# A change to a kernel

A Trainium2 kernel in raw Bass. Each change is traced through the code before it is run; then its result is given, and at the end why.

## The inputs

From the reference program:

~~~python
kernel_name = 'mk_cond_seq_d1_seqx_r2_a3c5b6'
~~~

The reference program's inputs, by name, type and shape:

~~~text
x: float32 [2, 2048, 576]
cond_1152: float32 [2, 576]
L0_cond_w_mod: float32 [576, 3456]
L0_cond_b_mod: float32 [3456]
L0_cond_w_qkv: float32 [576, 1728]
L0_cond_b_qkv: float32 [1728]
L0_cond_g_q: float32 [36]
L0_cond_g_k: float32 [36]
L0_cond_w_proj: float32 [576, 576]
L0_cond_b_proj: float32 [576]
L0_cond_w1: float32 [576, 2304]
L0_cond_b1: float32 [2304]
L0_cond_w2: float32 [2304, 576]
L0_cond_b2: float32 [576]
~~~

## The kernel

This version passes the check below. Parts that the changes do not touch are left out, as marked.

~~~python
import concourse.bass as bass
import numpy as np
from concourse import mybir
from collections import namedtuple
from contextlib import ExitStack
F32 = mybir.dt.float32
F16 = mybir.dt.float16
F32R = mybir.dt.float32r
BF16 = mybir.dt.bfloat16
I32 = mybir.dt.int32
ALU = mybir.AluOpType
ACT = mybir.ActivationFunctionType
AX = mybir.AxisListType
B, N, H = 2, 2048, 576
NH = 16
HD = H // NH
MLP = 4 * H
EPS = 1e-6
P = 128
KF = H // P
KT = H - KF * P
KC = KF + 1
CH = 512
TPC = CH // P
NCH = N // CH
NT = N // P
GH = 4
NG = NH // GH
GW = GH * HD
QK = 2 * GH
RW = HD + 1
HP = P // 2
# ... lines 33 to 36 left out
WS = 64.0
STEPS = NT // 2
# ... lines 39 to 53 stand in the diff
    shape[axis] = n
    return v.broadcast_to(shape)
class Start:
    AHEAD = 2
    SLICED = KC + 1
    COLS = 3 * GW
    def __init__(self, nc, ctx, keep, place, ps, wq, xhi, x, c, w_mod, b_mod, w_qkv, b_qkv, g_q, g_k, b2, gates_dram):
        sb = lambda n, s, d, at: place("st_" + n, s, d, at)
        sem = lambda n: ctx.enter_context(nc.semaphore("st_" + n))
# ... lines 63 to 69 left out
        self.rows = (sb("rows_first", [P, KC * P], F32, 103168), sb("rows_rest", [P, KC * P], F32, 207104))
# ... lines 71 to 124 left out
    def store_gates(self, sp):
        sp.wait_ge(self.gates_ready, 2)
        rows = self.gates_dram.rearrange("(b v n) -> b v n", b=B, v=3)
        for v, q, part in ((0, 0, 0), (1, 96, 0), (2, 96, 1)):
# ... lines 129 to 138 left out
        for p0, k, src in ((0, KF, tail), (KT, KF, tail), (0, KC, tail), (KT, KC, bias)):
            sp.dma_start(st[p0:p0 + KT, k, :, :], src).then_inc(self.landed[g], 16)
    def load_words(self, sp, n):
        g = self.AHEAD + n
        tail, bias = self.of_group(self.w_qkv[KF * P:H, :], g), self.of_group(bcast(self.b_qkv, 0, KT), g)
        part = lambda i, p0, p1: self.word[n][i][p0:p1, :].rearrange("p (t n) -> p t n", t=3)
        for k in range(KF):
            sp.dma_start(part(k, 0, P), self.of_group(self.w_qkv[k * P:(k + 1) * P, :], g)).then_inc(self.w_loaded, 16)
        for p0, i, src in ((0, KF, tail), (KT, KF, tail), (0, KC, tail), (KT, KC, bias)):
# ... lines 148 to 174 left out
    def rows_of(self, pe, s):
# ... lines 176 to 178 left out
        for k in range(KC):
# ... lines 180 to 183 left out
            rows = P if k < KF else KT + 1
# ... lines 185 to 189 left out
    def take_rows(self, act, s):
        n, rows = 32 * (2, 4)[s], self.rows[s]
# ... lines 192 to 206 left out
        for v, add in ((0, 0.0), (1, 1.0)):
# ... lines 208 to 250 left out
    def slice_at(self, G, u, late=0):
        return (G, u - 1 - late) if G in (0, 1) and isinstance(u, int) and 1 <= u - late <= self.SLICED else None
# ... lines 253 to 278 left out
    def low_word(self, dve, n, i):
        cols, word, wq = self.group_cols(self.AHEAD + n), self.word[n][i], self.wq
        dve.wait_ge(self.w_high, n * self.SLICED + i + 1)
        if i < KF:
            last = self.lower(wq[:, KF + i, cols], word, wq[:, i, cols])
        elif i == KF:
            last = self.lower(wq[KT:P, 8, cols], word[KT:P], self.word_hi[n][KT:P])
        else:
            last = self.lower(wq[96:97, 9, cols], word[96:97], self.word_hi[n][96:97])
        last.then_inc(self.w_low, 1)
# ... lines 289 to 298 left out
def attention_mlp(nc, keep, place, x, c, w_mod, b_mod, w_qkv, b_qkv, g_q, g_k, b2, sums_dram, den_dram, rden_dram, mods_dram, out, halves,
                  w_proj, b_proj, w1, b1, w2, gates_dram):
    with ExitStack() as ctx:
        sem = lambda n: ctx.enter_context(nc.semaphore("at_" + n))
        xf = x.rearrange("b n h -> (b n) h")
        GROUPS = B * NG
        TILES = (GROUPS - 1) * NT
# ... lines 306 to 314 left out
        sb = lambda n, s, d, at: place("at_" + n, s, d, at)
# ... lines 316 to 318 left out
        qk_even = sb("qk_even", [P, QK, N], F16, 75520)
        v32 = sb("v32", [P, 2 * NT, GH, RW], F32, 108288)
        qk_odd = sb("qk_odd", [P, QK, N], F16, 127232)
        stk = sb("stk", [P, 2, TPC, QK, P], F16, 127232)
        sq = sb("sq", [P, TPC, 2 * GW], F32, 143616)
        xc = sb("xc", [P, 2, TPC, QK, HD], F32, 148224)
        p = sb("p", [P, NP, 2 * CH], F32, 160000)
# ... lines 326 to 336 stand in the diff
        nmv = sb("nmv", [P, NT, 2], F32, 209664)
        nrstd = sb("nrstd", [P, 2, NT], F32, 209792)
        tssq = sb("tssq", [P, 2, QK], F32, 209920)
        diag = sb("diag", [P, P], F16, 209984)
# ... lines 341 to 347 left out
        ps = ctx.enter_context(nc.psum_tensor("at_ps", [P, 8, 512], F32))
        mm_bank = lambda i: ps[:, i, :]
        acc = ps[:, 4:6, :].rearrange("p a n -> p (a n)")
        row_bank = lambda G: ps[:, 7 if G else 5, :]
        tile_pair = ps[:, 6:8, :].rearrange("p a n -> p (a n)")
        def tile_bank(X, c0, c1):
            return tile_pair[:, bass.ds((X % 2) * CH + c0, c1 - c0)]
# ... lines 355 to 358 left out
        sq_ready, ssq_ready, msq_ready, hrstd_ready = sem("sq"), sem("ssq"), sem("msq"), sem("hrstd")
# ... lines 360 to 368 stand in the diff
        n_rows, n_hole, n_scaled, n_hat, n_hi, n_lo, n_turned = (
            sem("n_" + n) for n in ("rows", "hole", "scaled", "hat", "hi", "lo", "turned"))
        w_loaded, w_high, w_low, w_stored = sem("w_loaded"), sem("w_high"), sem("w_low"), sem("w_stored")
        SLICED = NG
# ... lines 373 to 381 left out
        rest = Mlp(nc, ctx, keep, place, ps, ends, x, sums_dram, den_dram, rden_dram, out, halves, b1, gates_dram)
        hole, hole_later = [qkT[(HATS_IN + 1) % 2], qkT[HATS_IN % 2], qkT[HATS_IN % 2]], [start.later[HATS_IN % 2], start.later[1 - HATS_IN % 2], start.later[1 - HATS_IN % 2]]
        hat_hi, hat_lo = ([t[:, e, HOLE:N] for t in hole] for e in range(2))
        hat_rows = [[t[:, e:e + 2, at:at + HALF] for t, e, at in zip(hole_later, es, (HOLE // 2, c, HOLE // 2))] for es, c in (((2, 4, 2), 0), ((4, 4, 4), HALF))]
        scale_row, shift_row = hat_rows
        halved = lambda ap: ap.rearrange("p (a n) -> p a n", a=2)
# ... lines 388 to 410 stand in the diff
            k, phase = divmod(u - 1, 3)
# ... lines 412 to 418 left out
        def _(sp):
            def load_x(t):
                if t >= 2:
                    sp.wait_ge(y_ready, t - 1)
                sp.dma_start(xin[:, (t % 2) * TPC:(t % 2 + 1) * TPC, :],
                             xf[t * CH:(t + 1) * CH, :].rearrange("(i p) n -> p i n", p=P)).then_inc(x_loaded[t % 2], 16)
# ... lines 425 to 450 left out
            sp.wait_ge(start.gates_stored, 16 * 3 * B)
            for stored, tiles in zip(tq_stored, STORED):
                sp.wait_ge(stored, 16 * tiles)
            def store_sums(G, u):
                U = G * UNITS + u
# ... lines 456 to 465 stand in the diff
            def load_hat(r):
                sp.wait_ge(n_lo, r + 1)
                sp.dma_start(xy[:, 0:H], xf[N + r * P:N + r * P + P, :]).then_inc(n_loaded, 16)
            def unit(G, u):
# ... lines 470 to 473 left out
                if G in HAT_GROUPS and u == 0:
                    sp.wait_ge(scores_ready, G * UNITS * STEPS)
# ... lines 476 to 478 left out
                if G == HATS_IN and u == LATE_FROM:
                    sp.wait_ge(scores_ready, (G * UNITS + UNITS // 2) * STEPS)
# ... lines 481 to 507 left out
                if 0 <= i < SLICES:
                    src, half, r0, cols = slices[i]
# ... lines 510 to 521 left out
                if r is not None:
# ... lines 523 to 525 left out
                    for part, whole in ((hat_hi, xhi), (hat_lo, xlo)):
                        sp.dma_start_transpose(whole[:, :, r * P:(r + 1) * P], part[hat_in(G, u)[2]]).then_inc(n_turned, 16)
# ... lines 528 to 530 left out
            store_sums(GROUPS - 1, UNITS - 1)
            sp.wait_ge(oT_stored, OS * (GROUPS * UNITS + OT))
            rest.sync(sp)
        @block.gpsimd
        def _(pool):
            def head(Hh):
                part, h, a = (Hh // GH) % 2, Hh % GH, Hh % 2
# ... lines 538 to 562 stand in the diff
                    pool.tensor_tensor(tssq[:, 1, :], tssq[:, 0, :], keep.head_eps[:, 0:QK], ALU.add).then_inc(t_msq, 1)
                pool.wait_ge(t_msq, X + 1)
                pool.tensor_tensor(tssq[:, 1, :], tssq[:, 1, :], keep.power[:, 0:QK], ALU.pow).then_inc(t_rstd, 1)
            def rstd_of(t):
                pool.wait_ge(mv_ready, t + 1)
                pool.tensor_tensor(rstd[:, 0, :], mv[:, :, 1], keep.eps[:, 0:TPC], ALU.add).then_inc(var_ready, 1)
                pool.wait_ge(var_ready, t + 1)
                pool.tensor_tensor(rstd[:, 1, :], rstd[:, 0, :], keep.power[:, 0:TPC], ALU.pow).then_inc(rstd_ready, 1)
            def power(m):
                t, i0, i1 = PARTS[m][0:3]
                cols = slice(i0 * QK, i1 * QK)
                if m < SINGLES_FROM:
                    pool.wait_ge(ssq_ready, m + 1)
                    pool.tensor_tensor(ssq[:, t % 2, 1, cols], ssq[:, t % 2, 0, cols], keep.head_eps[:, cols], ALU.add).then_inc(msq_ready, 1)
# ... lines 577 to 592 left out
            for k in range(KC):
                pool.wait_ge(aff_ready, k + 1)
                pool.tensor_copy(xhi[:, k, 0:CH], aff[:, k % 2, :]).then_inc(xhi_ready, 1)
# ... lines 596 to 605 left out
            pool.memset(v32[:, :, :, HD:RW], 1.0).then_inc(start.ones_ready, 1)
            power(1)
            pool.wait_ge(start.low, 2)
# ... lines 609 to 634 stand in the diff
                    pool.wait_ge(n_var, 1)
                    pool.tensor_tensor(nrstd[:, 1, :], nrstd[:, 0, :], keep.power[:, 0:NT], ALU.pow).then_inc(n_rstd, 1)
                if (G in HAT_GROUPS and u == 0) or (G == HATS_IN and u == LATE_FROM):
                    n = 2 if G > HATS_IN else int(u == LATE_FROM)
                    pool.wait_ge(n_rows, 16 * (1, 3, 4)[n])
# ... lines 640 to 645 stand in the diff
                    rest.gpsimd_early(pool, u)
            rest.gpsimd(pool)
        @block.scalar
        def _(act):
            def tile_high(X):
                act.wait_ge(t_yg, X + 1)
                act.wait_ge(t_stored, 16 * X + 16)
                act.copy(tstk[:, :, 1:1 + HD], txc[:, :, :]).then_inc(t_high, 1)
            def tile_high_again():
                act.copy(tstk[:, 0:GH, 1 + 2 * HD:SW], txc[:, 0:GH, :])
                act.copy(tstk[:, GH:QK, 1 + HD:1 + 2 * HD], txc[:, GH:QK, :]).then_inc(t_high, 1)
            def tile_v(X, row):
# ... lines 658 to 663 stand in the diff
                act.activation(txc[:, :, :].rearrange("p e d -> p (e d)"), tile_bank(X, 0, 2 * GW), ACT.Square).then_inc(t_sq, 1)
            def hat_high(n, r):
                act.wait_ge(n_hat, r + 1)
                act.wait_ge(n_turned, 32 * r + 32)
                act.copy(hat_hi[n][:, 0:H], xy[:, 0:H])
                act.copy(hat_hi[n][:, H:KC * P], xy[:, KF * P:H]).then_inc(n_hi, 1)
            def word_high(i):
                act.wait_ge(w_loaded, 16 * i + 16)
                act.wait_ge(w_stored, 32 * i + 32)
                act.activation(word_hi, word, ACT.Copy, scale=WS).then_inc(w_high, 1)
            def unit(G, u, sliced=False):
                U = G * UNITS + u
                at_end = isinstance(u, int) and u == UNITS - 1
                first = isinstance(u, int) and U == 0
                X = U + 1
                tail, fresh = G < GROUPS - 1, G < GROUPS - 2 or (G == GROUPS - 2 and not at_end)
                row = (G % 2) * NT if at_end else ((G + 1) % 2) * NT + u + 1
                for s in range(STEPS):
# ... lines 682 to 695 stand in the diff
                    if fresh and s == (4 if at_end else 2):
                        tile_v(X, row)
                    if fresh and s == 4:
                        tile_square(X)
                    if hat_in(G, u):
                        phase, r, area = hat_in(G, u)
                        if phase == 0 and s == 5:
# ... lines 703 to 711 stand in the diff
            def affine(t, k):
# ... lines 713 to 720 left out
                if t:
                    act.wait_ge(aff_ready, n + 1)
                    act.copy(xhi[:, k, t * CH:(t + 1) * CH], aff[:, n % 2, :]).then_inc(xhi_ready, 1)
# ... lines 724 to 738 left out
            def high(m):
# ... lines 740 to 745 left out
                part, heads = stk[:, t % 2, i0:i1, :, :], xc[:, t % 2, i0:i1, :, :]
# ... lines 747 to 804 left out
            tile_v(0, NT)
# ... lines 806 to 808 left out
            for G in range(GROUPS):
# ... lines 810 to 815 stand in the diff
            def tile_sum(X):
                dve.wait_ge(t_sq, X + 1)
                nc.vector.tensor_reduce(tssq[:, 0, :], txc[:, :, :], AX.X, ALU.add).then_inc(t_ssq, 1)
# ... lines 819 to 828 left out
            def tile_low(X):
                dve.wait_ge(t_high, 2 * X + 2)
                for e, at in ((0, 1 + HD), (GH, 1 + 2 * HD)):
                    last = nc.vector.tensor_tensor(tstk[:, e:e + GH, at:at + HD], txc[:, e:e + GH, :], tstk[:, e:e + GH, 1:1 + HD], ALU.subtract)
                last.then_inc(t_low, 1)
# ... lines 834 to 856 stand in the diff
                    return 2 * (u - half)
                if isinstance(u, int) and s in (0, 1) and half < G * UNITS + u <= UNITS:
                    return 2 * (G * UNITS + u - half) - 1
                return None
            def hat_scaled(n, r):
# ... lines 862 to 864 left out
                dve.wait_ge(n_loaded, 16 * (NT + r + 1))
                nc.vector.scalar_tensor_tensor(out=halved(xy[:, 0:H]), in0=halved(xy[:, 0:H]), scalar=nmv[:, r, 0:1], in1=scale_row[n],
                                               op0=ALU.subtract, op1=ALU.mult).then_inc(n_scaled, 1)
            def hat_shifted(n, r):
                dve.wait_ge(n_scaled, r + 1)
                nc.vector.scalar_tensor_tensor(out=halved(xy[:, 0:H]), in0=halved(xy[:, 0:H]), scalar=nrstd[:, 1, r:r + 1], in1=shift_row[n],
                                               op0=ALU.mult, op1=ALU.add).then_inc(n_hat, 1)
            def hat_lower(n, r):
                dve.wait_ge(n_hi, r + 1)
                nc.vector.tensor_tensor(hat_lo[n][:, 0:H], xy[:, 0:H], hat_hi[n][:, 0:H], ALU.subtract).then_inc(n_lo, 1)
            def unit(G, u, sliced=False):
                U = G * UNITS + u
                at_end = isinstance(u, int) and u == UNITS - 1
                first = isinstance(u, int) and U == 0
                X = U + 1
                tail, fresh = G < GROUPS - 1, G < GROUPS - 2 or (G == GROUPS - 2 and not at_end)
                for s in range(STEPS):
                    n = U * STEPS + s
# ... lines 883 to 902 stand in the diff
                        for h in range(2):
# ... lines 904 to 908 left out
                    if hat_in(G, u):
# ... lines 910 to 918 left out
                        if phase == 2 and s == 1:
# ... lines 920 to 927 stand in the diff
                        rest.vector_early(dve, u, s)
# ... lines 929 to 964 left out
            def low_x(t, k):
                n, rows = t * KC + k, P if k < KF else KT
# ... lines 967 to 985 left out
            def low(m):
                t, i0, i1 = PARTS[m][0:3]
                part = stk[:, t % 2, i0:i1, :, :]
# ... lines 989 to 1059 left out
            for G in range(GROUPS):
                with dve.If(dve_unsafe > 0):
                    with dve.Fori(0, GH * NT) as n:
# ... lines 1063 to 1069 left out
                        nc.vector.tensor_copy(qkT[G % 2][0:1, bass.ds(h, 1), bass.ds(i * P, P)].rearrange("p a n -> p (a n)"),
                                              row_bank(G)[0:1, 0:P]).then_inc(g_done, 1)
                    dve.nop()
# ... lines 1073 to 1079 stand in the diff
            def scores(G, U, h, qc, s):
                pe.wait_ge(exp_done, U * STEPS + s + 1)
                qk = qkT[G % 2]
                keys = P if on_whole(U, s) else HP
# ... lines 1084 to 1089 left out
            def on_whole(U, s):
                V, t = divmod(U * STEPS + s - LAG, STEPS)
                return V < 0 or is_split(V, t)
            def bank_of(U):
                return slice((U % 2) * CH, (U % 2 + 1) * CH)
            def sums(U, s):
                G, h = U // UNITS, U % UNITS // NCH
                pe.wait_ge(exp_done, U * STEPS + s + 3)
                for a in range(2):
                    last = nc.tensor.matmul(acc[a * HP:a * HP + RW, bank_of(U)], v32[:, (G % 2) * NT + 2 * s + a, h, :], p[:, s % NP, a * CH:(a + 1) * CH],
# ... lines 1100 to 1120 stand in the diff
                ops = list(split_products(xhi, xlo, wq, slice(t * P, (t + 1) * P), slice(None)))
                g, count = G % NG, len(ops)
                if some.start == 0:
                    if t == 0 and G in (1, 2, 3):
                        pe.wait_ge(*((start.low, 2) if G == 1 else (start.w_low, start.SLICED * (G - 1))))
# ... lines 1126 to 1207 left out
            def attend(G, u):
                h, qc, U = u // NCH, u % NCH, G * UNITS + u
                at_end = u == UNITS - 1
                fresh = G < GROUPS - 2 or (G == GROUPS - 2 and not at_end)
                for s in range(STEPS):
# ... lines 1213 to 1218 left out
                    if u == 0 and G and s == 0:
                        pe.wait_ge(t_stored, 16 * G * NT + 16)
                    scores(G, U, h, qc, s)
# ... lines 1222 to 1236 stand in the diff
                        rest.tensor_early(pe, u, s)
            for G in range(GROUPS):
                with pe.If(pe_unsafe > 0):
                    with pe.Fori(0, GH * NT) as n:
                        g, h, i = G * GH * NT + n, n // NT, n % NT
# ... lines 1242 to 1245 left out
                        else:
                            pe.wait_ge(t_stored, 16 * G * NT + 16)
                            pe.wait_ge(t_yn, G * UNITS + 1)
                        pe.wait_ge(exp_done, G * UNITS * STEPS + 2)
# ... lines 1250 to 1264 left out
def head_rows(k):
    f, end = k * P, min((k + 1) * P, H)
    while f < end:
        h, d = f // HD, f % HD
        heads = (end - f) // HD if d == 0 else 0
        width = heads * HD if heads else min(HD - d, end - f)
        yield f - k * P, f - k * P + width, h, max(heads, 1)
        f += width
Halves = namedtuple("Halves", "wp w1 w2")
Ends = namedtuple("Ends", "t_mm t_yn t_stored scores_ready pv_done exp_done oT_ready oT_stored")
class Mlp:
    UNITS_DONE = B * NG * UNITS
    TILES = (B * NG - 1) * NT
    CHUNKS = B * NCH
    DW = NH * N // P
    SLICES = KC + 1 + KC * (MLP // H) + FT
    DEN_IN, INVERT_IN = 12, 14
    MULTIPLY_IN, LOW_IN = ({u: k for k, u in enumerate(at)} for at in ((1, 3, 4, 5, 7), (2, 4, 5, 6, 8)))
# ... lines 1283 to 1289 left out
    MULTIPLY_AT, HIGH_AT, LOW_AT = ({f + at: k for k, f in enumerate((1, 4, 8, 11, 14))} for at in (0, 1, 2))
    LATE = 4
    WITH_DOWN = ((0, 1), (2, 3), (4,), ())
    def __init__(self, nc, ctx, keep, place, ps, ends, x, sums_dram, den_dram, rden_dram, out, halves, b1, gates_dram):
        sb = lambda n, s, d, at: place("ml_" + n, s, d, at)
        sem = lambda n: ctx.enter_context(nc.semaphore("ml_" + n))
# ... lines 1296 to 1298 left out
        self.sums_dram, self.den_dram, self.rden_dram, self.gates_dram = sums_dram, den_dram, rden_dram, gates_dram
# ... lines 1300 to 1306 left out
        self.slot = held[:, :].rearrange("p (s v n) -> p s v n", s=2, v=3)
# ... lines 1308 to 1311 left out
        self.part = sb("part", [P, 2, H], F32, 103680)
        self.x1 = sb("x1", [P, 2 * TPC, H], F32, 108288)
        self.w2s = sb("w2s", [P, 2, FT, H], F16, 126720)
        hid = sb("hid", [P, FT, 2, CH], F16, 168192)
        self.hhi, self.hlo = hid[:, :, 0, :], hid[:, :, 1, :]
        self.den = [sb(f"den{b}", [P, 2 * self.DW], F32, (207104, 203008)[b]) for b in range(B)]
        self.g32 = sb("g32", [P, 2, CH], F32, 205056)
        self.stats = sb("stats", [P, TPC, 2, 6], F32, 209152)
        self.mv = sb("mv", [P, TPC, 2], F32, 209344)
        self.rstd = sb("rstd", [P, 2, TPC], F32, 209376)
# ... lines 1322 to 1327 stand in the diff
            sem("stats"), sem("mv"), sem("var"), sem("rstd"), sem("y"), sem("x1b"))
        self.xt_ready, self.aff_ready, self.xhi_ready, self.xlo_ready = (
# ... lines 1330 to 1332 left out
        self.gates_loaded, self.b1_loaded = sem("gates_loaded"), sem("b1_loaded")
        self.blank, self.wp_loaded, self.w1_loaded, self.w2_loaded = sem("blank"), sem("wp_loaded"), sem("w1_loaded"), sem("w2_loaded")
# ... lines 1335 to 1341 stand in the diff
    def total(self, k):
        return self.slot[:, k % 2, 0, :]
    def den_half(self, t, b):
        return t[b * NCH:(b + 1) * NCH, :, :].rearrange("c h t -> (c h t)").rearrange("(p n) -> p n", p=P)
# ... lines 1346 to 1357 left out
    def load_sums(self, sp, J, ks):
        for k in ks:
            rows = P if k < KF else KT
            loaded = self.held_loaded[k % 2]
# ... lines 1362 to 1369 stand in the diff
    def load_x(self, sp, J):
        sp.wait_ge(self.stored, 16 * J if J else 16)
        sp.dma_start(self.x1[:, (J % 2) * TPC:(J % 2 + 1) * TPC, :],
                     self.xf[J * CH:(J + 1) * CH, :].rearrange("(i p) n -> p i n", p=P)).then_inc(self.x_loaded, 16)
    def load_wp(self, sp):
        wp, rows = self.wp, lambda half, r0, r1: self.halves.wp[half, r0:r1, :]
        for half in range(2):
            sp.dma_start(wp[:, half * KF:(half + 1) * KF, :], rows(half, 0, KF * P).rearrange("(k p) n -> p k n", p=P)).then_inc(self.wp_loaded, 16)
            sp.dma_start(wp[half * KT:(half + 1) * KT, 8, :], rows(half, KF * P, H)).then_inc(self.wp_loaded, 16)
        sp.wait_ge(self.blank, 1)
        sp.dma_start(wp[0:KT, 9, :], rows(0, KF * P, H)).then_inc(self.wp_loaded, 16)
        for half, row in ((0, 64), (1, 96)):
            sp.dma_start(wp[row:row + 1, 9, :], rows(half, H, H + 1)).then_inc(self.wp_loaded, 16)
    def load_w1(self, sp):
        w1, rows = self.w1, lambda half, r0, r1: self.halves.w1[half, r0:r1, :]
        for half in range(2):
            sp.dma_start(w1[:, half * KF:(half + 1) * KF, :], rows(half, 0, KF * P).rearrange("(k p) n -> p k n", p=P)).then_inc(self.w1_loaded, 16)
            for odd in range(2):
                side = (half + odd) % 2
                pick = lambda ap: ap.rearrange("p (f a n) -> p a f n", a=2, n=P)[:, odd, :, :]
                sp.dma_start(pick(w1[side * KT:(side + 1) * KT, 8, :]), pick(rows(half, KF * P, H))).then_inc(self.w1_loaded, 16)
    def load_w2(self, sp):
# ... lines 1392 to 1398 stand in the diff
    def sync_early(self, sp, u):
        ends = self.ends
        if u == 0:
            sp.wait_ge(ends.t_mm, self.TILES)
            sp.wait_ge(ends.t_stored, 16 * self.TILES + 16)
            sp.wait_ge(ends.scores_ready, (self.UNITS_DONE - UNITS) * STEPS)
# ... lines 1405 to 1407 left out
        if u == 1:
            sp.wait_ge(ends.pv_done, (self.UNITS_DONE - UNITS) * STEPS + 1)
# ... lines 1410 to 1428 left out
        for J in range(self.CHUNKS - 1):
# ... lines 1430 to 1438 left out
        last = self.CHUNKS - 1
# ... lines 1440 to 1455 left out
        for J in range(self.CHUNKS):
# ... lines 1457 to 1474 left out
    def affine(self, act, J, k):
# ... lines 1476 to 1480 left out
        if J:
            act.wait_ge(self.aff_ready, n + 1)
            act.copy(self.xhi[:, k, :], self.aff[:, k % 2, :]).then_inc(self.xhi_ready, 1)
# ... lines 1484 to 1488 left out
    def scalar(self, act):
# ... lines 1490 to 1496 left out
        for J in range(self.CHUNKS):
# ... lines 1498 to 1501 left out
                    self.high_o(act, J + 1, self.HIGH_AT[f])
# ... lines 1503 to 1523 stand in the diff
            self.low_o(dve, 0, self.LOW_IN[u])
# ... lines 1525 to 1565 left out
    def vector(self, dve):
# ... lines 1567 to 1570 left out
        def last_residual(J, i, r):
            for half in range(2):
                cols = slice(half * HALF, (half + 1) * HALF)
                row, part = self.x1[:, (J % 2) * TPC + i, cols], self.part[:, i % 2, cols]
# ... lines 1575 to 1600 left out
        def hidden(J, f):
# ... lines 1602 to 1605 left out
            nc.vector.tensor_tensor(self.hlo[:, f, :], self.g32[:, f % 2, :], self.hhi[:, f, :], ALU.subtract).then_inc(self.hlo_ready, 1)
# ... lines 1607 to 1616 left out
        for J in range(self.CHUNKS):
            more = J + 1 < self.CHUNKS
            for f in range(FT):
                if J == 0 and f == FT - 1:
                    dve.wait_ge(self.rden_stored, 16 * B)
                hidden(J, f)
# ... lines 1623 to 1628 stand in the diff
            if more:
# ... lines 1630 to 1661 left out
    def tensor(self, pe):
# ... lines 1663 to 1680 left out
        def up(J):
            pe.wait_ge(self.xlo_ready, KC * (J + 1) + 1)
            cols = lambda f: slice(f * P, (f + 1) * P)
            def tails(closing, opening):
                for f in closing + opening:
                    side = slice((f % 2) * KT, (f % 2 + 1) * KT)
# ... lines 1687 to 1733 left out
        for J in range(self.CHUNKS):
# ... lines 1735 to 1739 left out
class Keep:
    def __init__(self, ctx, nc):
        sb = lambda n, s, d: ctx.enter_context(nc.sbuf_tensor(n, s, d))
# ... lines 1743 to 1748 left out
        self.ones16 = sb("ones16", [P, 1], F16)
        self.gain = sb("gain", [P, HD], F32)
# ... lines 1751 to 1758 stand in the diff
                    nc.dram_tensor("w1_halves", (2, H, MLP), F16, kind="Internal").ap(),
                    nc.dram_tensor("w2_halves", (2, MLP, H), F16, kind="Internal").ap())
    with ExitStack() as ctx:
        keep = Keep(ctx, nc)
        def place(name, shape, dtype, at):
# ... lines 1764 to 1771 left out
def kernel(**inputs):
# ... lines 1773 to 1783 left out
    gates_dram = nc.dram_tensor("gates_row", (B * 3 * H,), F32, kind="Internal").ap()
    dit_block(nc, *args, out, o_dram, gates_dram)
    return _run(nc, [arrays], core_ids=[0]).results[0]["out_0"]
~~~

## The check

Each version is built for the chip and then run in the instruction-level simulator with its race detector on. The run must end, and the outputs must be finite and agree with the reference within bounds. A version can fail by a data race, a semaphore race, a deadlock, NaN or inf, wrong values, a read of memory that it has not written, or a refusal by the build. The simulator fills memory that was never written with NaN and refuses most reads of bytes that still belong to an earlier tile.

## Change 1, to the kernel above

~~~diff
--- before.py
+++ after.py
@@ -39,15 +39,15 @@
 UNITS = GH * NCH
 LAG = 3
 NP = 4
-SPLIT = (0, 4, 5, 6, 7)
-BY_POOL = (0, 4, 5, 7)
+SPLIT = (4, 5, 6, 7)
 SPLITS = len(SPLIT)
-NR, NL = 2, 4
+NZ, NL = 2, 4
 VW = HP + RW
-LOW_AT, OWN_LOW_AT = LAG + 1, 6
+LOW_AT = LAG + 1
+TOP = -4096
 SAFE = 64.0
 OT = 2
-OS = 2 * 16
+OS = 4 * 16
 def bcast(ap, axis, n):
     v = ap.unsqueeze(axis)
     shape = list(v.shape)
@@ -326,11 +326,12 @@
         xin = sb("xin", [P, 2 * TPC, H], F32, 159488)
         y = sb("y", [P, TPC, KC * P], F32, 177920)
         aff = sb("aff", [P, 2, CH], F32, 188160)
-        pr = sb("pr", [P, NR, 2 * CH], F32R, 176384)
+        p_top = sb("p_top", [P, NP, 2 * CH], F32R, 160000)
+        cut = sb("cut", [P, NZ, 2 * CH], F32, 176384)
         rest_of_p = sb("rest_of_p", [P, NL, 2 * CH], BF16, 184576)
         vr = sb("vr", [P, 2, 2 * SPLITS, VW], F32R, 192768)
-        v16 = sb("v16", [P, 2 * SPLITS, RW], F16, 200848)
-        oT = sb("oT", [RW, CH], F32, 201856)
+        v16 = sb("v16", [P, 2, 2 * SPLITS, RW], F16, 199232)
+        oT = sb("oT", [VW, CH], F32, 201856)
         tstk = sb("tstk", [P, QK, P], F16, 203904)
         txc = sb("txc", [P, QK, HD], F32, 205952)
         xy = sb("xy", [P, KC * P], F32, 207104)
@@ -360,9 +361,9 @@
         yn_ready, yg_ready, high_ready, low_ready = sem("yn"), sem("yg"), sem("high"), sem("low")
         tq_stored = [sem(f"tq_stored{n}") for n in range(len(STORED))]
         scores_ready, exp_done, pv_done = sem("scores"), sem("exp"), sem("pv")
-        half_ready, oT_ready, oT_stored = sem("half"), sem("oT"), sem("oT_stored")
-        rounded_by_pool, rounded_by_dve, low_p_ready, low_p_used = sem("rounded_by_pool"), sem("rounded_by_dve"), sem("low_p"), sem("low_p_used")
-        v_blank, v_high, head_ready, v16_ready = sem("v_blank"), sem("v_high"), sem("head"), sem("v16")
+        oT_ready, oT_stored = sem("oT"), sem("oT_stored")
+        cut_ready, low_p_ready, low_p_used = sem("cut"), sem("low_p"), sem("low_p_used")
+        v_blank, v_high, head_ready = sem("v_blank"), sem("v_high"), sem("head")
         t_mm, t_sq, t_ssq, t_msq, t_rstd, t_yn, t_yg, t_high, t_low, t_stored = (
             sem("t_" + n) for n in ("mm", "sq", "ssq", "msq", "rstd", "yn", "yg", "high", "low", "stored"))
         n_loaded, n_stats, n_mv, n_var, n_rstd = (sem("n_" + n) for n in ("loaded", "stats", "mv", "var", "rstd"))
@@ -388,23 +389,8 @@
         SPLIT_UNITS = (GROUPS - 1) * UNITS
         split_number = lambda U, s: U * SPLITS + SPLIT.index(s)
         splits_before = lambda U: min(U, SPLIT_UNITS) * SPLITS
-        unit_of = lambda n: (n // SPLITS, SPLIT[n % SPLITS])
-        v_rows = ((0, 1, 0), (SPLIT[1], STEPS, 1))
         def is_split(U, s):
-            return s in SPLIT and U < SPLIT_UNITS
-        def wait_rounded(engine, U, s):
-            if s in BY_POOL:
-                engine.wait_ge(rounded_by_pool, U * len(BY_POOL) + BY_POOL.index(s) + 1)
-            else:
-                others = [t for t in SPLIT if t not in BY_POOL]
-                engine.wait_ge(rounded_by_dve, U * len(others) + others.index(s) + 1)
-        def wait_rounding(engine, U, s):
-            engine.wait_ge(exp_done, U * STEPS + s + 3)
-            n = split_number(U, s)
-            if n >= NR:
-                V, t = unit_of(n - NR)
-                engine.wait_ge(pv_done, V * STEPS + t + 2)
-                engine.wait_ge(low_p_ready, n - NR + 1)
+            return s in SPLIT and 0 <= U < SPLIT_UNITS
         def hat_in(G, u):
             if G not in HAT_GROUPS or not isinstance(u, int) or not 1 <= u <= 3 * HAT_TRIPLES[G - HATS_IN]:
                 return None
@@ -456,10 +442,11 @@
                 C, h = (G // NG) * NCH + u % NCH, (G % NG) * GH + u // NCH
                 sp.wait_ge(oT_ready, U + 1 + OT)
                 sp.wait_ge(oT_stored, OS * (U + OT))
-                sp.dma_start(sums_dram[bass.ds(C, 1), bass.ds(h * HD, HD), :].rearrange("c d t -> (c d) t"),
-                             oT[0:HD, :]).then_inc(oT_stored, 16)
-                sp.dma_start(den_dram[bass.ds(C, 1), bass.ds(h, 1), :].rearrange("c h t -> (c h) t"),
-                             oT[HD:RW, :]).then_inc(oT_stored, 16)
+                for part, p0 in ((0, 0), (1, HP)):
+                    sp.dma_start(sums_dram[part, bass.ds(C, 1), bass.ds(h * HD, HD), :].rearrange("c d t -> (c d) t"),
+                                 oT[p0:p0 + HD, :]).then_inc(oT_stored, 16)
+                    sp.dma_start(den_dram[part, bass.ds(C, 1), bass.ds(h, 1), :].rearrange("c h t -> (c h) t"),
+                                 oT[p0 + HD:p0 + RW, :]).then_inc(oT_stored, 16)
             def load_row(r):
                 sp.wait_ge(n_mv, r + 1)
                 sp.dma_start(xy[:, 0:H], xf[N + r * P:N + r * P + P, :]).then_inc(n_loaded, 16)
@@ -538,25 +525,15 @@
                 if Hh == 0:
                     pool.wait_ge(raw_ready, RAWS)
                     pool.wait_ge(v_blank, 1)
+                else:
+                    pool.wait_ge(exp_done, (Hh * NCH - 1) * STEPS + 3)
                 if Hh >= 2:
                     pool.wait_ge(low_p_used, (Hh - 1) * NCH * SPLITS)
-                pieces = [(slice(part * NT + 2 * s0, part * NT + 2 * s1), slice(2 * j, 2 * (j + s1 - s0))) for s0, s1, j in v_rows]
-                for rows, at in pieces:
-                    last = pool.tensor_copy(vr[:, a, at, 0:RW], v32[:, rows, h, :])
-                last.then_inc(v_high, 1)
+                rows = v32[:, part * NT + 2 * SPLIT[0]:part * NT + 2 * SPLIT[-1] + 2, h, :]
+                pool.tensor_copy(vr[:, a, :, 0:RW], rows).then_inc(v_high, 1)
+                pool.tensor_copy(v16[:, a, :, :], rows)
                 pool.wait_ge(v_high, Hh + 1)
-                for rows, at in pieces:
-                    last = pool.tensor_tensor(vr[:, a, at, HP:HP + HD], v32[:, rows, h, 0:HD], vr[:, a, at, 0:HD].bitcast(F32), ALU.subtract)
-                last.then_inc(head_ready, 1)
-            def half_head(U, piece):
-                part, h = U // UNITS % 2, U % UNITS // NCH
-                s0, s1, j = v_rows[piece]
-                if U:
-                    pool.wait_ge(low_p_used, (U - 1) * SPLITS + 1 if piece == 0 else U * SPLITS)
-                pool.tensor_copy(v16[:, 2 * j:2 * (j + s1 - s0), :], v32[:, part * NT + 2 * s0:part * NT + 2 * s1, h, :]).then_inc(v16_ready, 1)
-            def round_p(U, s):
-                wait_rounding(pool, U, s)
-                pool.tensor_copy(pr[:, split_number(U, s) % NR, :], p[:, s % NP, :]).then_inc(rounded_by_pool, 1)
+                pool.tensor_tensor(vr[:, a, :, HP:HP + HD], rows[:, :, 0:HD], vr[:, a, :, 0:HD].bitcast(F32), ALU.subtract).then_inc(head_ready, 1)
             def tile_power(X):
                 if X in EPS_BY_POOL:
                     pool.wait_ge(t_ssq, X + 1)
@@ -609,26 +586,10 @@
             pool.memset(vr[:, :, :, :].bitcast(F32), 0.0).then_inc(v_blank, 1)
             for m in range(2, len(PARTS)):
                 power(m)
+            tile_power(0)
             head(0)
-            tile_power(0)
             for U in range(GROUPS * UNITS):
                 G, u = U // UNITS, U % UNITS
-                if is_split(U, 0):
-                    round_p(U, 0)
-                if u % NCH == 0 and U < SPLIT_UNITS:
-                    half_head(U, 0)
-                if u % NCH == NCH - 1 and U + 1 < SPLIT_UNITS:
-                    head(U // NCH + 1)
-                for s in BY_POOL[1:]:
-                    if is_split(U, s) and s < 6:
-                        round_p(U, s)
-                if u % NCH == 0 and U < SPLIT_UNITS:
-                    half_head(U, 1)
-                if U + 1 < TILES:
-                    tile_power(U + 1)
-                for s in BY_POOL[1:]:
-                    if is_split(U, s) and s >= 6:
-                        round_p(U, s)
                 if U == RSTD_IN * UNITS:
                     pool.wait_ge(n_mv, NT + 1)
                     pool.tensor_tensor(nrstd[:, 0, :], nmv[:, :, 1], keep.eps[:, 0:1].broadcast_to([P, NT]), ALU.add).then_inc(n_var, 1)
@@ -640,6 +601,10 @@
                     if n < 2:
                         pool.memset(hat_lo[n][:, H:KC * P], 1.0)
                     pool.tensor_scalar(scale_row[n], scale_row[n], 1.0, None, ALU.add).then_inc(n_hole, 1)
+                if u % NCH == NCH - 1 and U + 1 < SPLIT_UNITS:
+                    head(U // NCH + 1)
+                if U + 1 < TILES:
+                    tile_power(U + 1)
                 if start.slice_at(G, u):
                     start.centre_word(pool, *start.slice_at(G, u))
                 if G == GROUPS - 1:
@@ -658,6 +623,11 @@
                 act.wait_ge(t_mm, X + 1)
                 act.activation(v32[:, bass.ds(row, 1), :, 0:HD].rearrange("p a h d -> p (a h) d"), tile_bank(X, 2 * GW, 3 * GW).rearrange("p (h d) -> p h d", d=HD),
                                ACT.Copy, scale=1.0 / WS)
+            def keep_sums(U):
+                act.wait_ge(low_p_used, splits_before(U))
+                act.wait_ge(pv_done, U * STEPS + 1)
+                act.wait_ge(oT_stored, (U + 1) * OS)
+                act.copy(oT[:, :], acc[0:VW, ((U + 1) % 2) * CH:((U + 1) % 2 + 1) * CH]).then_inc(oT_ready, 1)
             def tile_square(X):
                 act.wait_ge(t_low, X + 1)
                 act.wait_ge(t_high, 2 * X + 1)
@@ -682,14 +652,16 @@
                     n = U * STEPS + s
                     act.wait_ge(scores_ready, n + 1)
                     V, t = divmod(n - NP, STEPS)
-                    if n >= NP and is_split(V, t):
-                        act.wait_ge(low_p_ready, split_number(V, t) + 1)
-                    elif n >= NP:
+                    if V >= 0:
                         act.wait_ge(pv_done, n + 1 - NP + 1)
-                    elif s == 0:
+                        if is_split(V, t):
+                            act.wait_ge(low_p_ready, split_number(V, t) + 1)
+                    elif n == 0:
                         act.wait_ge(start.gates_stored, 16 * 3 * B)
                     act.activation(p[:, s % NP, :], ps[:, 2 * (s % 2):2 * (s % 2) + 2, :].rearrange("p a n -> p (a n)"),
                                    ACT.Exp).then_inc(exp_done, 1)
+                    if sliced and s == 1:
+                        word_high(U - SLICED * UNITS)
                     if tail and s == 3:
                         tile_high(U)
                         tile_high_again()
@@ -703,9 +675,9 @@
                             hat_high(area, r)
                         if phase == 2 and s == 3:
                             hat_high(area, r + 1)
-                    if sliced and s == 6:
-                        word_high(U - SLICED * UNITS)
-                    if s == 6 and start.slice_at(G, u, 1):
+                    if s == 6 and not first:
+                        keep_sums(U)
+                    if s == 5 and start.slice_at(G, u, 1):
                         start.high_word(act, *start.slice_at(G, u, 1))
                     if G == GROUPS - 1:
                         rest.scalar_early(act, u, s)
@@ -810,6 +782,7 @@
                 sliced = min(max(SLICES - (G - SLICED) * UNITS, 0), UNITS) if G >= SLICED else 0
                 for u in range(UNITS):
                     unit(G, u, u < sliced)
+            keep_sums(GROUPS * UNITS)
             rest.scalar(act)
         @block.vector
         def _(dve):
@@ -834,23 +807,18 @@
             def word_lower(i):
                 dve.wait_ge(w_high, i + 1)
                 nc.vector.scalar_tensor_tensor(out=word_lo, in0=word, scalar=WS, in1=word_hi, op0=ALU.mult, op1=ALU.subtract).then_inc(w_low, 1)
-            def round_p(U, s):
-                wait_rounding(dve, U, s)
-                nc.vector.tensor_copy(pr[:, split_number(U, s) % NR, :], p[:, s % NP, :]).then_inc(rounded_by_dve, 1)
+            def cut_p(U, s):
+                n = split_number(U, s)
+                dve.wait_ge(exp_done, U * STEPS + s + 3)
+                if n >= NZ:
+                    dve.wait_ge(low_p_ready, n - NZ + 1)
+                nc.vector.tensor_scalar(cut[:, n % NZ, :].bitcast(I32), p[:, s % NP, :].bitcast(I32), TOP, None, ALU.bitwise_and).then_inc(cut_ready, 1)
             def low_p(U, s):
                 n = split_number(U, s)
-                wait_rounded(dve, U, s)
+                dve.wait_ge(cut_ready, n + 1)
                 if n >= NL:
                     dve.wait_ge(low_p_used, n - NL + 1)
-                nc.vector.tensor_tensor(rest_of_p[:, n % NL, :], p[:, s % NP, :], pr[:, n % NR, :].bitcast(F32), ALU.subtract).then_inc(low_p_ready, 1)
-            def keep_sums(U):
-                bank = slice(((U + 1) % 2) * CH, ((U + 1) % 2 + 1) * CH)
-                dve.wait_ge(low_p_used, splits_before(U))
-                dve.wait_ge(pv_done, U * STEPS + 1)
-                dve.wait_ge(oT_stored, (U + 1) * OS)
-                nc.vector.tensor_copy(oT[:, :], acc[HP:HP + RW, bank]).then_inc(half_ready, 1)
-                dve.wait_ge(half_ready, U)
-                nc.vector.tensor_tensor(oT[:, :], acc[0:RW, bank], oT[:, :], ALU.add).then_inc(oT_ready, 1)
+                nc.vector.tensor_tensor(rest_of_p[:, n % NL, :], p[:, s % NP, :], cut[:, n % NZ, :], ALU.subtract).then_inc(low_p_ready, 1)
             def stats_row(G, u, s):
                 half = UNITS // 2
                 if G == STATS_IN and isinstance(u, int) and u >= half and s in (4, 5):
@@ -883,20 +851,19 @@
                     if tail and s == 0:
                         tile_normal(U)
                     dve.wait_ge(exp_done, n + 3)
+                    if sliced and s == 2:
+                        word_lower(U - SLICED * UNITS)
                     if tail and s == 3:
                         tile_low(U)
-                    if s == 4 and not first:
-                        keep_sums(U)
                     if s == 4 and start.slice_at(G, u):
                         start.sum_word(dve, *start.slice_at(G, u))
-                    if fresh and s == 4:
+                    if s == 5 and start.slice_at(G, u, 1):
+                        start.low_word(dve, *start.slice_at(G, u, 1))
+                    if is_split(U, s):
+                        cut_p(U, s)
+                        low_p(U, s)
+                    if fresh and s == 5:
                         tile_sum(X)
-                    if is_split(U, s):
-                        if s not in BY_POOL:
-                            round_p(U, s)
-                        low_p(U, s)
-                    if s == 6 and start.slice_at(G, u, 1):
-                        start.low_word(dve, *start.slice_at(G, u, 1))
                     r = stats_row(G, u, s)
                     if r is not None and s % 4 == 0:
                         dve.wait_ge(n_loaded, 16 * r + 16)
@@ -920,8 +887,6 @@
                             hat_shifted(area, r + 1)
                         if phase == 2 and s == 5:
                             hat_lower(area, r + 1)
-                    if sliced and s == 6:
-                        word_lower(U - SLICED * UNITS)
                     if G == GROUPS - 2 and isinstance(u, int) and u == rest.INVERT_IN and s == 5:
                         rest.invert_den(dve, 0)
                     if G == GROUPS - 1:
@@ -1073,7 +1038,6 @@
                 sliced = min(max(SLICES - (G - SLICED) * UNITS, 0), UNITS) if G >= SLICED else 0
                 for u in range(UNITS):
                     unit(G, u, u < sliced)
-            keep_sums(GROUPS * UNITS)
             rest.vector(dve)
         @block.tensor
         def _(pe):
@@ -1100,21 +1064,19 @@
                                             start=(s == 0), stop=(s == STEPS - 1), skip_group_check=True)
                 last.then_inc(pv_done, 1)
             def sums_high(U, s):
-                Hh, k, n = U // NCH, SPLIT.index(s), split_number(U, s)
-                if U % NCH == 0:
+                Hh, k = U // NCH, SPLIT.index(s)
+                if U % NCH == 0 and k == 0:
                     pe.wait_ge(head_ready, Hh + 1)
-                wait_rounded(pe, U, s)
+                pe.wait_ge(exp_done, U * STEPS + s + 3)
                 for a in range(2):
-                    last = nc.tensor.matmul(acc[0:VW, bank_of(U)], vr[:, Hh % 2, 2 * k + a, :], pr[:, n % NR, a * CH:(a + 1) * CH],
-                                            start=(s == 0 and a == 0), stop=False, skip_group_check=True)
+                    last = nc.tensor.matmul(acc[0:VW, bank_of(U)], vr[:, Hh % 2, 2 * k + a, :], p_top[:, s % NP, a * CH:(a + 1) * CH],
+                                            start=False, stop=False, skip_group_check=True)
                 last.then_inc(pv_done, 1)
             def sums_low(U, s):
                 Hh, k, n = U // NCH, SPLIT.index(s), split_number(U, s)
-                if U % NCH == 0:
-                    pe.wait_ge(v16_ready, 2 * Hh + (2 if k else 1))
                 pe.wait_ge(low_p_ready, n + 1)
                 for a in range(2):
-                    last = nc.tensor.matmul(acc[a * HP:a * HP + RW, bank_of(U)], v16[:, 2 * k + a, :], rest_of_p[:, n % NL, a * CH:(a + 1) * CH],
+                    last = nc.tensor.matmul(acc[a * HP:a * HP + RW, bank_of(U)], v16[:, Hh % 2, 2 * k + a, :], rest_of_p[:, n % NL, a * CH:(a + 1) * CH],
                                             start=False, stop=(s == STEPS - 1), skip_group_check=True)
                 last.then_inc(low_p_used, 1)
             def tile_products(X, t, G, some):
@@ -1222,15 +1184,13 @@
                     if s == LAG:
                         pe.wait_ge(oT_ready, U - 1 + OT)
                     if s == LOW_AT and 0 < U <= SPLIT_UNITS:
-                        for t in SPLIT[1:]:
+                        for t in SPLIT:
                             sums_low(U - 1, t)
                     V, t = divmod(U * STEPS + s - LAG, STEPS)
-                    if is_split(V, t) and V >= 0:
+                    if is_split(V, t):
                         sums_high(V, t)
                     elif V >= 0:
                         sums(V, t)
-                    if s == OWN_LOW_AT and U < SPLIT_UNITS:
-                        sums_low(U, 0)
                     if fresh and s < 2 and U:
                         tile_products(U + 1, 0 if at_end else u + 1, G + (2 if at_end else 1), range(7 * s, 7 * s + 7))
                     if G == GROUPS - 1:
@@ -1322,6 +1282,7 @@
         self.b1col = sb("b1col", [P, FT], F32, 209408)
         self.held_loaded, self.x_loaded, self.stored = [sem("held_loaded0"), sem("held_loaded1")], sem("x_loaded"), sem("stored")
         self.den_loaded, self.rden_ready, self.rden_stored = sem("den_loaded"), sem("rden"), sem("rden_stored")
+        self.added, self.den_added = sem("added"), sem("den_added")
         self.o_ready, self.ohi_ready, self.olo_ready = sem("o"), sem("ohi"), sem("olo")
         self.pair_ready, self.pair_taken, self.x1_ready = sem("pair"), sem("pair_taken"), sem("x1r")
         self.stats_ready, self.mv_ready, self.var_ready, self.rstd_ready, self.y_ready, self.x1b_ready = (
@@ -1335,7 +1296,7 @@
         self.first_stats, self.first_mv, self.first_var, self.first_rstd, self.first_y = (
             sem("first_stats"), sem("first_mv"), sem("first_var"), sem("first_rstd"), sem("first_y"))
         sides = lambda k: (0,) if k < KF else (0, KT)
-        loads = [len(sides(k)) * (1 + len(list(head_rows(k)))) for k in range(KC)]
+        loads = [len(sides(k)) * (2 + len(list(head_rows(k)))) for k in range(KC)]
         self.sides = sides
         self.per_chunk = [sum(loads[a::2]) for a in range(2)]
         self.so_far = [sum(loads[k % 2:k + 1:2]) for k in range(KC)]
@@ -1362,8 +1323,9 @@
             if k >= 2:
                 sp.wait_ge(self.olo_ready, J * KC + k - 1)
             for side in self.sides(k):
-                sp.dma_start(self.slot[side:side + rows, k % 2, 0, :],
-                             self.sums_dram[J:J + 1, k * P:k * P + rows, :].rearrange("c d t -> (c d) t")).then_inc(loaded, 16)
+                for part in range(2):
+                    sp.dma_start(self.slot[side:side + rows, k % 2, part, :],
+                                 self.sums_dram[part, J:J + 1, k * P:k * P + rows, :].rearrange("c d t -> (c d) t")).then_inc(loaded, 16)
                 for p0, p1, h, heads in head_rows(k):
                     den = self.rden_dram[J:J + 1, h:h + heads, :].rearrange("c h t -> (c h) t")
                     sp.dma_start(self.slot[side + p0:side + p1, k % 2, 2, :], bcast(den, 1, (p1 - p0) // heads)).then_inc(loaded, 16)
@@ -1392,7 +1354,8 @@
         for half in range(2):
             sp.dma_start(self.w2s[:, half, :, :], self.halves.w2[half, :, :].rearrange("(f p) n -> p f n", p=P)).then_inc(self.w2_loaded, 16)
     def load_den(self, sp, b):
-        sp.dma_start(self.den[b][:, 0:self.DW], self.den_half(self.den_dram, b)).then_inc(self.den_loaded, 16)
+        for part in range(2):
+            sp.dma_start(self.den[b][:, part * self.DW:(part + 1) * self.DW], self.den_half(self.den_dram[part], b)).then_inc(self.den_loaded, 16)
     def store_rden(self, sp, b):
         sp.wait_ge(self.rden_ready, b + 1)
         sp.dma_start(self.den_half(self.rden_dram, b), self.den[b][:, self.DW:2 * self.DW]).then_inc(self.rden_stored, 16)
@@ -1503,21 +1466,28 @@
             if more:
                 for k in range(KC):
                     self.affine(act, J + 1, k)
+    def add_o(self, dve, J, k):
+        dve.wait_ge(self.held_loaded[k % 2], 16 * (self.per_chunk[k % 2] * J + self.so_far[k]))
+        self.nc.vector.tensor_tensor(self.total(k), self.total(k), self.slot[:, k % 2, 1, :], ALU.add).then_inc(self.added, 1)
     def multiply_o(self, dve, J, k):
-        dve.wait_ge(self.held_loaded[k % 2], 16 * (self.per_chunk[k % 2] * J + self.so_far[k]))
+        dve.wait_ge(self.added, J * KC + k + 1)
         self.nc.vector.tensor_tensor(self.total(k), self.total(k), self.slot[:, k % 2, 2, :], ALU.mult).then_inc(self.o_ready, 1)
     def low_o(self, dve, J, k):
         rows = P if k < KF else KT
         dve.wait_ge(self.ohi_ready, J * KC + k + 1)
         self.nc.vector.tensor_tensor(self.olo[0:rows, k, :], self.total(k)[0:rows, :], self.ohi[0:rows, k, :], ALU.subtract).then_inc(self.olo_ready, 1)
     def invert_den(self, dve, b):
-        dve.wait_ge(self.den_loaded, 16 * (b + 1))
+        dve.wait_ge(self.den_loaded, 16 * 2 * (b + 1))
+        self.nc.vector.tensor_tensor(self.den[b][:, 0:self.DW], self.den[b][:, 0:self.DW], self.den[b][:, self.DW:2 * self.DW], ALU.add).then_inc(self.den_added, 1)
+        dve.wait_ge(self.den_added, b + 1)
         self.nc.vector.reciprocal(self.den[b][:, self.DW:2 * self.DW], self.den[b][:, 0:self.DW]).then_inc(self.rden_ready, 1)
     def vector_early(self, dve, u, s):
         if u == 0 and s == 2:
             dve.wait_ge(self.ends.t_mm, self.TILES)
             self.nc.vector.memset(self.wp[64:P, 9, :], 0.0).then_inc(self.blank, 1)
             self.nc.vector.memset(self.olo[64:P, KF, :], 1.0)
+        if u in self.MULTIPLY_IN and s == 3:
+            self.add_o(dve, 0, self.MULTIPLY_IN[u])
         if u in self.MULTIPLY_IN and s == 5:
             self.multiply_o(dve, 0, self.MULTIPLY_IN[u])
         if u in self.LOW_IN and s == 1:
@@ -1623,6 +1593,7 @@
                 if J == 0 and f == FT // 2:
                     self.invert_den(dve, 1)
                 if more and f in self.MULTIPLY_AT:
+                    self.add_o(dve, J + 1, self.MULTIPLY_AT[f])
                     self.multiply_o(dve, J + 1, self.MULTIPLY_AT[f])
                 if more and f in self.LOW_AT:
                     self.low_o(dve, J + 1, self.LOW_AT[f])
@@ -1751,8 +1722,8 @@
         self.unsafe = sb("unsafe", [P, 1], I32)
         self.cols = sb("cols", [P, B, 4, KC], F32)
 def dit_block(nc, x, c, w_mod, b_mod, w_qkv, b_qkv, g_q, g_k, w_proj, b_proj, w1, b1, w2, b2, out, o_dram, gates_dram):
-    sums_dram = nc.dram_tensor("head_sums", (B * NCH, H, CH), F32, kind="Internal").ap()
-    den_dram = nc.dram_tensor("head_den", (B * NCH, NH, CH), F32, kind="Internal").ap()
+    sums_dram = nc.dram_tensor("head_sums", (2, B * NCH, H, CH), F32, kind="Internal").ap()
+    den_dram = nc.dram_tensor("head_den", (2, B * NCH, NH, CH), F32, kind="Internal").ap()
     rden_dram = nc.dram_tensor("head_rden", (B * NCH, NH, CH), F32, kind="Internal").ap()
     mods_dram = nc.dram_tensor("mod_rows", (2, H), F32, kind="Internal").ap()
     halves = Halves(nc.dram_tensor("w_proj_halves", (2, H + 1, H), F16, kind="Internal").ap(),
~~~

### Trace

1. Hunks in order.
 - Constants: SPLIT becomes (4,5,6,7), so SPLITS is 4. BY_POOL, NR and OWN_LOW_AT go; NZ=2, TOP=-4096 and OS=64 arrive.
 - Buffers: `p_top` (F32R) at 160000, `cut` at 176384, smaller `vr`, `v16` moved and doubled, `oT` with VW rows.
 - Semaphores: half, rounded_by_* and v16 go; cut arrives. Rounding helpers go.
 - SP: `store_sums` issues four DMAs into two DRAM parts.
 - Pool: `head` also fills v16; half_head and round_p go; loop order changes.
 - ACT: gains `keep_sums` at s==6; `word_high` moves to s==1; `high_word` moves to s==5; the p-slot wait changes.
 - DVE: cut_p and low_p; keep_sums goes; tile_sum and low_word move to s==5, word_lower to s==2.
 - PE: sums_high reads p_top with start=False; all lows run at LOW_AT.
 - Mlp: add_o, den add, load counts; DRAM tensors gain a leading 2.

2. Space, in bytes. HD=36, RW=37, VW=101. p_top: 160000+4*1024*4=176384, exactly over p. cut: 176384+2*1024*4=184576. rest_of_p: +4*1024*2=192768. vr: +2*8*101*4=6464, ending at 199232. v16: +2*8*37*2=1184, ending at 200416, below oT at 201856. oT: +2048=203904, where tstk starts. Nothing live overlaps within this set except the intended p/p_top pair.

3. Who writes p_top? ACT's `act.activation(p[:, s % NP, :]...Exp).then_inc(exp_done, 1)` writes the same bytes. sums_high waits `exp_done, U*STEPS+s+3`; the offset of 2 matches `dve.wait_ge(exp_done, n + 3)`, so exp n has ended. The slot is reused at n+4: ACT waits `pv_done, n+1-NP+1`, which is (n-4)+2, and pv_done carries an offset of 1 as in keep_sums. For n=8 (U=1,s=0): V=0,t=4, so pv_done 6 and low_p_ready 1. The DVE readers of p, cut then low, both precede low_p_ready 1. Both reader engines are covered.

4. Is p_top legal as an F32R operand when nothing rounds it? The array sees raw fp32 bits. The Trainium skill does not say how float32r treats the low 12 bits, nor whether the builder wants a rounding producer. vr's zero columns come from a `.bitcast(F32)` memset, so unrounded-typed writes to F32R bytes already exist. If the array rounded instead of cutting, high plus rest would err by about 2^-11 of p at most, and the numerator and the denominator column carry nearly the same bias. That leaves a risk, with no line deciding it.

5. Mask: `tensor_scalar(... bitcast(I32), TOP, None, ALU.bitwise_and)`. -4096 is 0xFFFFF000. The Trainium skill's page on DVE scalar operands and raw-bit mode says that bit-vector ops pass raw bits and that an immediate is a raw pattern, so cut = p with 12 low bits cleared. In and out are 4-byte SBUF. p-cut is exact, then goes to bf16. cut slot n%2 is rewritten after `low_p_ready, n-NZ+1`; low_p waits `cut_ready, n+1`, which the same-engine read needs.

6. PSUM flags. s=0 is no longer split, so `sums` runs with start=(s==0): a=0 writes rows 0..36 (quadrants 0,1), a=1 rows 64..100 (quadrants 2,3). The second start does not clear the first's quadrants. Then t=4 sums_high writes rows 0..100, start False: rows 0..36 and 64..100 accumulate. Rows 37..63: quadrant 1's bits are set by the s=0 write, so the zeros of vr add onto old data, or overwrite if bits are kept per element. Only the latter certainly gives zeros.

7. Does anyone use rows 37..63? The new `act.copy(oT[:, :], acc[0:VW, ...])` reads them. The stores take `oT[p0:p0 + HD]` and `oT[p0 + HD:p0 + RW]` with p0 0 and 64: rows 0..36 and 64..100. The middle never leaves oT. Could it be unwritten PSUM? At U=0 sums_high has written those rows before keep_sums(1). Whether banks 4 and 5 held finite data from the prologue is in lines left out; `mm_bank = lambda i: ps[:, i, :]` spans 128 rows. This is a small risk of NaN on the way.

8. keep_sums order. For U=1, s=6: low_p_used≥4, pv_done≥9, oT_stored≥128 (OS*2, the initial amount, in left-out lines; other users use OS symbolically). It reads bank 1+1=2%2=0, unit 0's. PE writes that bank again at U=2, s==3 after `oT_ready, U-1+OT`=3, which keep_sums(1) supplies from 2. ACT reads one bank while PE is in the other: no collision. The last unit is closed by `keep_sums(GROUPS * UNITS)`. For store U=0: oT_ready≥3, oT_stored≥128.

9. Cycle? ACT at s=6 waits for lows from PE step 4. Exp 6 needs scores step 6, which PE issues after step 4. PE step 4 needs low_p_ready 4U, which the previous unit's DVE steps give. DVE low_p(U,4) waits low_p_used 4U+4-... for n=4U: n-3, i.e. low (U-1,4), at PE step 4, whose scores need only exp step 2. Exp(U+1,0) needs low_p(U,4). This closes without a loop.

10. SP now waits for ACT s=6 instead of DVE s=4 for sums, while word_high waits w_loaded at ACT s=1. If SP issued slice i after store_sums(U-1) in the same unit, it would hang. The order inside SP's unit is left out; not guessed.

11. Pool head. Hh=4 at U=15: waits exp_done ≥ 15*8+3, so exp(15,0) is done; tile_v for row 15 ran at U=14, s=2, earlier on ACT. Rows read are part*16+8 to +15, so the row at_end writes (row 0) is not touched. Reuse: `low_p_used, (Hh-1)*NCH*SPLITS`; Hh=2 gives 16, units 0..3 all done, which covers vr and v16 slot 0. The v16 copy has no increment of its own, but `head_ready` on the later tensor_tensor follows it: each core reaches that instruction only after its share of the copy. PE waits head_ready at k==0 of each head's first unit, before any low.

12. Pool order: head and tile_power now follow hat work. tile_power(U+1) is needed by DVE only at unit U+1, s=0; the hat waits depend on scores already issued and on SP. tile_power(0) before head(0): head 0 is first needed at PE t=4. The v32 rows are overwritten a group later, after PE took that head.

13. DVE tile_sum at s=5 waits t_sq from ACT s=4, whose t_low came at DVE s=3. low_word at s=5 waits high_word at ACT s=5, fed by the centre in the unit before. Both forward.

14. Mlp. Loads per k: sides*(2+head pieces) equals two sums plus rden pieces. add_o waits held_loaded, multiply_o waits `added, J*KC+k+1`; k runs 0..4 in order. slot has v=3, so index 1 exists. den: DW=256, two halves; 16*2*(b+1) matches two DMAs; den_added b+1 precedes the reciprocal, which overwrites the upper half after the add read it.

15. Weighing. No printed line breaks an order or a count. The riskiest new access is PE reading p_top over ACT's p, closed by ACT's paired `pv_done` and `low_p_ready` waits. Remaining doubts, ranked: a builder rule on float32r producers, SP order in unseen lines, precision. A pass is expected.

Verdict before the run: it passes the check (chance of passing: 70 in 100).

### Result

The version read memory that it had not written, or went out of bounds.

~~~text
RuntimeError: Attempt to read data for sbuf tensor at_p_top (id: 42) accessed memory that's potentially conflicting with
  - at_p (line 1738, 
~~~

## Trying a fix

The simulator stops a read through tensor `at_p_top`, because its bytes conflict with `at_p`; the message is cut inside that entry, so further owners cannot be read from it. Step 3 recounts the access order and step 2 calls the pair intended, but neither treats ownership as the fault. Both tiles start at 160000 and hold 4*1024*4 = 16384 bytes. ACT writes `p[:, s % NP, :]` with `Exp`, then `sums_high` reads the same slot through `p_top`, which nothing writes. The added `p_top = sb("p_top", ...)` made a second owner, so no semaphore can cure it. The repair can give both dtypes one allocation. An F32R tile with an F32 view does this for every use of `p`, and follows the `vr` memset, which writes an F32R tile through `.bitcast(F32)`. No other printed tile is read in place of its live twin.

~~~diff
--- before.py
+++ after.py
@@ -323,9 +323,9 @@
         sq = sb("sq", [P, TPC, 2 * GW], F32, 143616)
         xc = sb("xc", [P, 2, TPC, QK, HD], F32, 148224)
-        p = sb("p", [P, NP, 2 * CH], F32, 160000)
+        p_top = sb("p", [P, NP, 2 * CH], F32R, 160000)
+        p = p_top[:, :, :].bitcast(F32)
         xin = sb("xin", [P, 2 * TPC, H], F32, 159488)
         y = sb("y", [P, TPC, KC * P], F32, 177920)
         aff = sb("aff", [P, 2, CH], F32, 188160)
-        p_top = sb("p_top", [P, NP, 2 * CH], F32R, 160000)
         cut = sb("cut", [P, NZ, 2 * CH], F32, 176384)
         rest_of_p = sb("rest_of_p", [P, NL, 2 * CH], BF16, 184576)
~~~

`Exp` and the high-half matmul now name one allocation, so the read finds bytes that its own tile holds. Addresses, counts and the 16384 bytes stay as they were. The main new risk is a build rule on F32R operands: the builder can now connect the matmul with an F32 producer that does not round, where `p_top` had none. Precision and the order inside SP's left-out unit are also untested. The zero fill of `vr` is a partial precedent, so a pass is slightly more likely than not. Chance of passing: 54 in 100.

The patched version was refused by the build.

~~~text
DOES NOT COMPILE: [INTERNAL_ERROR] [NCC_INLA001] Unhandled exception with message: === BIR verification failed ===
Reason: Instruction output is consumed by FP32r matmult I-16699 but is not rounded to FP32r
Instruction: I-2805
Opcode: Activation
Instruction Source: (Activation: I-2805)Source Kernel "kernel:"File "kernel.py",line 661
Output index: 0
Argument AP:
Access Pattern: [[4096,128],[1,1024]]
Offset: 0
Memory Location: {at_p}@SB<0,178080>(128x16384)#Internal DebugInfo: <at_p||[128, 4, 1024]>
[cut]
~~~

### A second try, on top of the first

The first fault is gone, and the first patch exposed a second one. Its cause was right, but an F32R view cannot give `p` a rounding producer. The build names Activation I-2805, which writes `at_p` with F32 elements, and rejects it because FP32r matmult I-16699 consumes that output unrounded; the rest is cut. The separate `p_top` had hidden the producer. Writing `Exp` itself as F32R risks losing the bits that `low_p` must keep. The integer mask does not declare an FP32r output either. The repair must supply a rounded operand: `cut` becomes F32R, a DVE `tensor_copy` fills it, `sums_high` reads it after `cut_ready`, and `low_p` subtracts that same value. Because PE now reads `cut`, slot n % NZ also needs `pv_done` of split n-NZ: V*STEPS+t+2, as in the former `wait_rounding`.

~~~diff
--- before.py
+++ after.py
@@ -45,5 +45,4 @@
 VW = HP + RW
 LOW_AT = LAG + 1
-TOP = -4096
 SAFE = 64.0
 OT = 2
@@ -323,10 +322,9 @@
         sq = sb("sq", [P, TPC, 2 * GW], F32, 143616)
         xc = sb("xc", [P, 2, TPC, QK, HD], F32, 148224)
-        p_top = sb("p", [P, NP, 2 * CH], F32R, 160000)
-        p = p_top[:, :, :].bitcast(F32)
+        p = sb("p", [P, NP, 2 * CH], F32, 160000)
         xin = sb("xin", [P, 2 * TPC, H], F32, 159488)
         y = sb("y", [P, TPC, KC * P], F32, 177920)
         aff = sb("aff", [P, 2, CH], F32, 188160)
-        cut = sb("cut", [P, NZ, 2 * CH], F32, 176384)
+        cut = sb("cut", [P, NZ, 2 * CH], F32R, 176384)
         rest_of_p = sb("rest_of_p", [P, NL, 2 * CH], BF16, 184576)
         vr = sb("vr", [P, 2, 2 * SPLITS, VW], F32R, 192768)
@@ -812,6 +810,8 @@
                 dve.wait_ge(exp_done, U * STEPS + s + 3)
                 if n >= NZ:
+                    V, k = divmod(n - NZ, SPLITS)
+                    dve.wait_ge(pv_done, V * STEPS + SPLIT[k] + 2)
                     dve.wait_ge(low_p_ready, n - NZ + 1)
-                nc.vector.tensor_scalar(cut[:, n % NZ, :].bitcast(I32), p[:, s % NP, :].bitcast(I32), TOP, None, ALU.bitwise_and).then_inc(cut_ready, 1)
+                nc.vector.tensor_copy(cut[:, n % NZ, :], p[:, s % NP, :]).then_inc(cut_ready, 1)
             def low_p(U, s):
                 n = split_number(U, s)
@@ -819,5 +819,5 @@
                 if n >= NL:
                     dve.wait_ge(low_p_used, n - NL + 1)
-                nc.vector.tensor_tensor(rest_of_p[:, n % NL, :], p[:, s % NP, :], cut[:, n % NZ, :], ALU.subtract).then_inc(low_p_ready, 1)
+                nc.vector.tensor_tensor(rest_of_p[:, n % NL, :], p[:, s % NP, :], cut[:, n % NZ, :].bitcast(F32), ALU.subtract).then_inc(low_p_ready, 1)
             def stats_row(G, u, s):
                 half = UNITS // 2
@@ -1065,10 +1065,10 @@
                 last.then_inc(pv_done, 1)
             def sums_high(U, s):
-                Hh, k = U // NCH, SPLIT.index(s)
+                Hh, k, n = U // NCH, SPLIT.index(s), split_number(U, s)
                 if U % NCH == 0 and k == 0:
                     pe.wait_ge(head_ready, Hh + 1)
-                pe.wait_ge(exp_done, U * STEPS + s + 3)
+                pe.wait_ge(cut_ready, n + 1)
                 for a in range(2):
-                    last = nc.tensor.matmul(acc[0:VW, bank_of(U)], vr[:, Hh % 2, 2 * k + a, :], p_top[:, s % NP, a * CH:(a + 1) * CH],
+                    last = nc.tensor.matmul(acc[0:VW, bank_of(U)], vr[:, Hh % 2, 2 * k + a, :], cut[:, n % NZ, a * CH:(a + 1) * CH],
                                             start=False, stop=False, skip_group_check=True)
                 last.then_inc(pv_done, 1)
~~~

The matmul now consumes an F32R `tensor_copy` output, the form that `pr` had in the passing kernel. High and low use one rounded value, and sizes stay equal. The new wait could form a cycle: split (U,7) waits for `sums_high` (U,5), at PE step 0 of U+1. That step needs exp (U,6), not this copy, and the former ring had the same dependence. Left-out SP order and the moved `keep_sums` remain untested, so a pass is likely but not certain. Chance of passing: 66 in 100.

The patched version passed the check.

The pass confirms the rounded `cut` operand and its slot waits together, in the simulator only; the patched version was not run on a chip. Try 2 says "The first fault is gone", but the build refused that version before any read. The patch cures the fault, giving up the mask and PE's direct read of `p`. ACT's `act.wait_ge(pv_done, n + 1 - NP + 1)` is now more than a split slot of `p` needs; it could hold for unsplit steps only.

## Why change 1 failed

Two rules decide the case. The stated check refuses most reads of bytes that still belong to an earlier tile, and it tracks ownership by tensor. Equal addresses and correct semaphores do not lift that.

The build adds the second: a compute instruction whose output an FP32r matmult consumes, a `memset` such as the zero fill of `vr` apart, must write it rounded to FP32r. The first patch put the exponentials and the matmult operand into one tensor, and so broke this rule. The F32 view that `Exp` writes through rounds nothing.

Before the change `pr` satisfied both: `tensor_copy(pr[...], p[...])` wrote its bytes under its own name and as F32R, and PE waited for that copy through `wait_rounded`.

On a chip the aliased address would hold the exponentials, and `exp_done` at U*STEPS+s+3 orders the read after the write, so the ownership fault is the checker's alone. Whether the array treats unrounded float32r words as the mask TOP assumes was not run.

The trace in hindsight. Step 2 computed that `p_top` lies "exactly over p" and dismissed it as "the intended p/p_top pair". Step 3 asked "Who writes p_top?" and answered with an activation whose destination is `p`; equal bytes were taken for equal ownership. The two `sb(...)` declarations with no printed write to `p_top` showed this before the run.

Step 4 asked whether the builder wants a rounding producer, and step 15 ranked that doubt first. The first patch ran into exactly that rule. Step 4 took the `vr` memset through `.bitcast(F32)` as support, but the build accepted that zero fill and still refused the unrounded activation. Step 15 did pick the right access as the riskiest, but called it closed by ACT's waits and did not ask which tensor owns the bytes.

The recounts in steps 3, 8, 11 and 14 agree with the code. The doubt in steps 6 and 7 about rows 37 to 63 starts from the output rows and start flags of `sums` and `sums_high`, which the patched version keeps.

To carry over. When a change declares a second named tensor over live bytes to read them in another dtype, check that at each read the bytes read were last written under that new name; semaphores that order the underlying bytes do not satisfy this simulator. If the new dtype is float32r and a matmul reads it, check too that the instruction that writes the operand rounds to it; a bitcast alone does not.
